# A change to a kernel

A Trainium2 kernel in raw Bass. Each change is traced through the code before it is run; then its result is given, and at the end why.

## The inputs

The reference program's inputs, by name, type and shape:

~~~text
L0_attn_a_x: float32 [32, 256, 128]
L0_attn_a_Wq: float32 [128, 128]
L0_attn_a_Wk: float32 [128, 128]
L0_attn_a_Wq2: float32 [128, 128]
L0_attn_a_Wk2: float32 [128, 128]
L0_attn_a_Wv: float32 [128, 128]
L0_attn_a_Wproj: float32 [128, 128]
L0_attn_b_W_charge: float32 [1, 128]
L0_attn_b_b_charge: float32 [1]
L0_attn_b_W_shell: float32 [64, 128]
L0_attn_b_b_shell: float32 [64]
L0_attn_b_omega: float32 [32, 64]
L0_attn_b_rff_bias: float32 [32]
L0_attn_b_W_combine: float32 [64, 320]
L0_attn_b_W_v: float32 [128, 128]
L0_attn_b_b_v: float32 [128]
L0_attn_b_W_out: float32 [128, 128]
L0_attn_b_b_out: float32 [128]
L0_attn_b_log_temp: float32 []
L0_ffn_centroids: float32 [8, 128]
L0_ffn_ln_g: float32 [128]
L0_ffn_ln_b: float32 [128]
L0_ffn_w1: float32 [8, 128, 512]
L0_ffn_b1: float32 [8, 512]
L0_ffn_w2: float32 [8, 512, 128]
L0_ffn_b2: float32 [8, 128]
~~~

## The kernel

This version passes the check below. Parts that the changes do not touch are left out, as marked.

~~~python
import math
from contextlib import ExitStack
import concourse.bass as bass
from concourse import mybir
F32 = mybir.dt.float32
BF16 = mybir.dt.bfloat16
I32 = mybir.dt.int32
U32 = mybir.dt.uint32
U16 = mybir.dt.uint16
ALU = mybir.AluOpType
ACT = mybir.ActivationFunctionType
AX = mybir.AxisListType
P = 128
D = 128
B, T = 32, 256
TOKENS = B * T
TILES = TOKENS // P
PER = T // P
H = 16
DH = D // H
# ... lines 21 to 24 left out
SLOTS = CAP // P
SHELL, RFF, ORDER = 64, 32, 4
NM = ORDER + 1
# ... lines 28 to 30 left out
PASSES = 8
CHUNKS = 8
CANDS = 15
# ... lines 34 to 37 left out
ROOM = 1
def wait_apart(eng, semaphore, value, passed):
    eng.wait_ge(semaphore, value)
    eng.sem_inc(passed, 1)
class Chain:
    def __init__(self, eng, sem):
        self.eng, self.sem, self.n = eng, sem, 0
# ... lines 45 to 50 left out
    def sem(name):
        used.append(nc.alloc_semaphore(name))
        return used[-1]
# ... lines 54 to 56 left out
def build(nc, d):
    with ExitStack() as whole:
# ... lines 59 to 97 left out
        norm_rows = nc.dram_tensor("norm_rows", (TOKENS, D), F32, kind="Internal").ap()
# ... lines 99 to 153 left out
def statistics(nc, sem, k, tag, twice=False):
    with ExitStack() as ctx:
        def sb(name, shape, dt=F32):
            return ctx.enter_context(nc.sbuf_tensor(f"{name}_{tag}", shape, dt))
# ... lines 158 to 197 left out
def attention_a(nc, sem, d, k):
# ... lines 199 to 207 left out
    with ExitStack() as ctx:
        def sb(name, shape, dt=F32):
            return ctx.enter_context(nc.sbuf_tensor(f"{name}_aa", shape, dt))
# ... lines 211 to 240 left out
        v_done = sem("aa_v_done")
# ... lines 242 to 255 left out
        y_done = sem("aa_y_done")
# ... lines 257 to 266 left out
        def at(n, count=1):
            return slice(n, n + count) if isinstance(n, int) else bass.ds(n, count)
        def later(g):
            return not isinstance(g, int) or g > 0
        with nc.Block() as block:
# ... lines 272 to 285 left out
                def add(g, t):
                    pool.wait_ge(terms_done, 3 * (PER * g + t + 1))
                    if later(g):
                        pool.wait_ge(turned, 2 * g)
                    pool.tensor_tensor(roped[:, t, :, :, :].rearrange("p s h e -> p (s h e)"), straight[:, t, :, :].rearrange("p s e -> p (s e)"),
                                       crossed[:, t, :, :].rearrange("p s e -> p (s e)"), ALU.add).then_inc(roped_done, 1)
# ... lines 292 to 299 left out
                def turn(g, par, more):
                    if more:
                        add(g + 1, 1)
                    for n in DIAGONAL:
                        mask(g, n)
                    if more >= 2:
                        add(g + 2, 0)
# ... lines 307 to 358 left out
                def turn(g, par, more):
                    copy_first(g, 0)
                    copy_first(g, 1)
                    if later(g):
                        copy_z(g - 1)
                    copy_first(g, 2)
                    if more:
                        spread_queries(g + 1, 1 - par, (0, 1))
                    copy_first(g, 3)
                    if more:
                        spread_queries(g + 1, 1 - par, (2, 3))
                    copy_first(g, 4)
                    if more:
                        copy_v(g + 1, 1 - par)
                        copy_keys(g + 1, 1 - par)
                    if more >= 2:
                        copy_xt(g + 2)
                    copy_first(g, 5)
                    if more >= 3:
                        normalise(g + 3)
# ... lines 379 to 381 left out
            def _(dve):
                dve.tensor_reduce(own[:], k["ident"][:].rearrange("p (r j e) -> p j r e", r=4, j=4), AX.XY, ALU.add).then_inc(own_done, 1)
                dve.wait_ge(weights, 128)
                def rotate(g, t):
# ... lines 386 to 391 left out
                    for a in range(2):
                        here, there = slice(a * DH // 2, (a + 1) * DH // 2), slice((1 - a) * DH // 2, (2 - a) * DH // 2)
# ... lines 394 to 404 left out
                def add_x(g):
                    dve.wait_ge(y_done, g + 1)
                    xs = k["x"][:, at(PER * g, PER), :]
# ... lines 408 to 416 left out
                def turn(g, par, more):
                    product(g, 0)
                    if more:
                        rotate(g + 1, 1)
                    product(g, 1)
                    product(g, 2)
                    if later(g):
                        add_x(g - 1)
                    product(g, 3)
                    product(g, 4)
                    product(g, 5)
                    if more >= 2:
                        rotate(g + 2, 0)
# ... lines 430 to 432 left out
            def _(pe):
                pe.wait_ge(weights, 128)
                def turn_xn(g):
# ... lines 436 to 438 left out
                    for t in range(PER):
                        mm = pe.transpose(p_misc[:, t * P:(t + 1) * P], xn[:, t, :], k["ident"][:])
                    mm.then_inc(xt_done, 1)
                def projection(g, t):
# ... lines 443 to 447 left out
                    for c in range(4):
                        mm = pe.matmul(p_turn[32 * c:32 * c + 32, :], xn_t[:, t * P + 32 * c:t * P + 32 * c + 32],
                                       w_qk[:].rearrange("p s q n e -> p (s q n e)"), start=True, stop=True)
                    mm.then_inc(proj_done, 1)
                def values(g):
# ... lines 453 to 455 left out
                    for t in range(PER):
                        for c in range(4):
                            mm = pe.matmul(p_misc[32 * c:32 * c + 32, T + t * P:T + (t + 1) * P],
                                           xn_t[:, t * P + 32 * c:t * P + 32 * c + 32], w_v[:], start=True, stop=True)
                    mm.then_inc(v_done, 1)
                def turn_side(g, side):
# ... lines 462 to 464 left out
                    for half in range(HALVES):
                        for t in range(PER):
                            at_col = (half * PER + t) * P
                            mm = pe.transpose(p_turn[:, at_col:at_col + P], roped[:, t, side, half, :], k["ident"][:])
                    mm.then_inc(turned, 1)
                def scores(g, par, n):
# ... lines 471 to 477 left out
                    for kind in range(KINDS):
                        for b in range(2):
                            rows = slice(32 * (2 * b + kind), 32 * (2 * b + kind) + 32)
# ... lines 481 to 486 left out
                def z(g, par, n):
# ... lines 488 to 496 left out
                    for b in range(2):
                        for c in range(4):
# ... lines 499 to 501 left out
                            mm = pe.matmul(p_z[32 * c:32 * c + 32, queries * P:(queries + 1) * P], v[par][:, keys, 32 * h:32 * h + 32],
                                           patt[n % LAG][:, b, c, :], start=begins, stop=ends)
                    mm.then_inc(z_done, 1)
                def output(g):
                    pe.wait_ge(z_copied, g + 1)
                    pe.wait_ge(xt_copied, min(g + 3, B) if isinstance(g, int) else g + 3)
                    for t in range(PER):
                        for c in range(4):
                            mm = pe.matmul(p_misc[32 * c:32 * c + 32, t * P:(t + 1) * P], z_t[:, t * P + 32 * c:t * P + 32 * c + 32],
                                           w_proj[:], start=True, stop=True)
                    mm.then_inc(y_done, 1)
# ... lines 513 to 553 left out
def normalise_for_experts(nc, sem, d, k, norm_rows, layer):
    tag = f"n{layer}"
    steps = TILES // GROUP
    NB = 4
    with ExitStack() as ctx:
        def sb(name, shape, dt=F32):
            return ctx.enter_context(nc.sbuf_tensor(f"{name}_{tag}", shape, dt))
# ... lines 561 to 563 left out
        statistics(nc, sem, k, tag, twice=True)
        norm = [sb(f"norm{i}", [P, GROUP, D]) for i in range(NB)]
        norm_t = [sb(f"norm_t{i}", [P, GROUP, P]) for i in range(2)]
        scores = k["scores"]
# ... lines 568 to 582 left out
        rows = norm_rows.rearrange("(n p) d -> p n d", p=P)
# ... lines 584 to 586 left out
        def at(n, count=1):
            return slice(n, n + count) if isinstance(n, int) else bass.ds(n, count)
        with nc.Block() as block:
            @block.sync
            def _(sp):
# ... lines 592 to 596 left out
                def turn(g, b, i):
                    sp.wait_ge(norm_done, GROUP * g + GROUP)
                    sp.dma_start(rows[:, at(GROUP * g, GROUP), :], norm[b][:]).then_inc(stored[b], 16)
                plan(sp, turn)
                for counter in stored:
                    sp.wait_ge(counter, ROOM + 16 * (steps // NB))
            @block.vector
            def _(dve):
                def turn(g, b, i):
                    dve.wait_ge(stored[b], ROOM + 16 * i)
                    dve.wait_ge(turned, g + 1)
                    for j in range(GROUP):
                        n = GROUP * g + j
                        dve.tensor_scalar(norm[b][:, j, :], k["x"][:, at(n), :].rearrange("p a e -> p (a e)"), k["rstd_2"][:, at(n)],
                                          k["shift_2"][:, at(n)], ALU.mult, ALU.add).then_inc(norm_done, 1)
                    if g >= NB:
                        place(g - NB, b)
# ... lines 614 to 621 left out
                dve.tensor_scalar(flip[:], scores[:].bitcast(I32), 31, -2**31, ALU.arith_shift_right, ALU.bitwise_or).then_inc(kept, 1)
                dve.wait_ge(kept, 1)
                dve.tensor_tensor(key[:], scores[:].bitcast(I32), flip[:], ALU.bitwise_xor).then_inc(kept, 1)
                dve.wait_ge(kept, 2)
                dve.tensor_scalar(flip[:], key[:], 16, 0xffff, ALU.arith_shift_right, ALU.bitwise_and).then_inc(kept, 1)
                dve.tensor_scalar(scores[:].bitcast(I32), key[:], 0xffff, None, ALU.bitwise_and).then_inc(kept, 1)
                dve.wait_ge(kept, 4)
                dve.tensor_copy(k["high_key"][:], flip[:]).then_inc(kept, 1)
                dve.tensor_copy(k["low_key"][:], scores[:].bitcast(I32)).then_inc(kept, 1)
            @block.tensor
            def _(pe):
                pe.wait_ge(k["norm_consts"], 16 * 3)
                def turn_rows(g, b):
                    pe.wait_ge(norm_done, GROUP * g + GROUP)
                    pe.wait_ge(copied, g + 1)
                    for j in range(GROUP):
                        mm = pe.transpose(p_t[b % 2][:, j * P:(j + 1) * P], norm[b % NB][:, j, :], k["ident"][:])
                    mm.then_inc(turned, 1)
                def turn_scores(g, par):
# ... lines 641 to 643 left out
                    pe.transpose(p_sct[g % NB][:, 0:P], sc_t[par][:], k["ident"][:]).then_inc(scores_turned, 1)
                turn_rows(0, 0)
                def turn(g, b, i):
                    if not isinstance(g, int) or g < steps - 1:
                        turn_rows(g + 1, b + 1)
                    pe.wait_ge(copied, g + 3)
                    pe.wait_ge(scores_copied, g + 1)
                    for j in range(GROUP):
                        mm = pe.matmul(p_sc[b % 2][32 * j:32 * j + 32, 0:P], k["cent"][:], norm_t[b % 2][:, j, :], start=True, stop=True)
                    mm.then_inc(scored, 1)
                    if g >= 2:
                        turn_scores(g - 2, b % 2)
# ... lines 656 to 661 left out
            def _(act):
                act.wait_ge(k["norm_consts"], 16 * 3)
                def turn(g, b, i):
                    act.wait_ge(turned, g + NB + 1)
                    act.wait_ge(scored, g + 1)
                    act.activation(norm_t[b % 2][:], p_t[b % 2][:, :].rearrange("p (j q) -> p j q", j=GROUP),
                                   ACT.Identity, bias=k["bias"][:, 0:1], scale=k["gain"][:, 0:1]).then_inc(copied, 1)
                    if g:
                        copy_scores(g - 1)
                def copy_scores(g):
                    act.wait_ge(scored, g + 3)
                    act.wait_ge(scores_turned, g + 1)
                    act.activation(sc_t[g % 2][:], p_sc[g % 2][:, 0:P], ACT.Identity).then_inc(scores_copied, 1)
                plan(act, turn)
                copy_scores(steps - 1)
def experts(nc, sem, d, k, norm_rows, ffn_rows, layer):
    tag = f"e{layer}"
    per = TILES // CHUNKS
    SPAN = TILES // 4
    HALF = PASSES // 2
    LOW, HIGH = 64, 16
    WIDE = 4
    with ExitStack() as ctx:
        def sb(name, shape, dt=F32):
            return ctx.enter_context(nc.sbuf_tensor(f"{name}_{tag}", shape, dt))
        def ps(name):
            return ctx.enter_context(nc.psum_tensor(f"{name}_{tag}", [P, 512], F32))
        digits, weight, before = k["digits"], k["weight"], k["before"]
# ... lines 690 to 700 left out
        passed = sb("passed", [P, CANDS])
# ... lines 702 to 737 left out
        rows = [sb(f"rows{i}", [P, SLOTS, D]) for i in range(2)]
# ... lines 739 to 747 left out
        p_y = [ps(f"p_y{i}") for i in range(2)]
        p_part = p_list[:, 2 * TILES:2 * TILES + LOW]
        p_idx = p_list[:, 2 * TILES + LOW:2 * TILES + LOW + 2 * SLOTS]
        x_done = sem(f"x_done_{tag}")
# ... lines 752 to 793 left out
        with nc.Block() as block:
            @block.sync
            def _(sp):
                def turn(e, par, half):
                    if isinstance(e, int) and e >= E:
                        return
                    at = bass.ds(e, 1) if not isinstance(e, int) else slice(e, e + 1)
                    w1_src = d["L0_ffn_w1"][at, :, :].rearrange("a p f -> (a p) f")
                    w2_src = d["L0_ffn_w2"][at, :, :].rearrange("a (p c) n -> (a p) c n", c=FC)
                    b1_src = d["L0_ffn_b1"][at, :].rearrange("a (p c) -> (a p) c", c=FC)
                    b2_src = d["L0_ffn_b2"][at, :].broadcast_to([P, D])
                    if not isinstance(e, int) or e > 1:
                        sp.wait_ge(y_copied, 2 * e - 2)
                    sp.dma_start(w1[par][:], w1_src).then_inc(wl[par], 16)
                    sp.dma_start(w2[par][:], w2_src).then_inc(wl[par], 16)
                    sp.dma_start(b1[par][:], b1_src).then_inc(wl[par], 16)
                    sp.dma_start(b2[par][:], b2_src).then_inc(wl[par], 16)
                plan(sp, turn)
            @block.vector
            def _(dve):
# ... lines 814 to 817 left out
                dve.tensor_copy(table[:], digits[:, HALF:PASSES, :, None].broadcast_to([P, HALF, CANDS, WIDE])).then_inc(sv, 1)
                dve.tensor_copy(first_cand[:], digits[:, HALF, :, None].broadcast_to([P, CANDS, WIDE])).then_inc(sv, 1)
# ... lines 820 to 822 left out
                    dve.tensor_reduce(fold[:, half, :, :], k["ident"][:].rearrange("p (c k h s) -> p h k s c", c=4, k=2, h=2)[:, half, :, :, :],
                                      AX.X, ALU.add).then_inc(sv, 1)
# ... lines 825 to 875 left out
                def turn(e, par, half):
# ... lines 877 to 887 left out
                    at = bass.ds(e, 1) if not isinstance(e, int) else slice(e, e + 1)
# ... lines 889 to 904 left out
                    for n in range(PASSES):
# ... lines 906 to 923 left out
                        if j > 1:
                            dve.wait_ge(prefixed, PREFIXES * e + (HALF - 2) * (n // HALF) + j - 1)
# ... lines 926 to 952 left out
            def _(pe):
                pe.wait_ge(consts, 16 * 6)
                pe.wait_ge(sv, SETUP)
                def turn(e, par, half):
# ... lines 957 to 959 left out
                    def turn_rows(h):
# ... lines 961 to 965 left out
                        for j in range(4):
                            mm = pe.transpose(p_t[:, j * P:(j + 1) * P], rows[par][:, 4 * h + j, :], k["ident"][:])
                        mm.then_inc(rt_done, 1)
# ... lines 969 to 975 left out
                    def down(t, c=c, par=par):
# ... lines 977 to 980 left out
                        for f in range(FC):
                            mm = pe.matmul(p_y[t // 4][:, (t % 4) * D:(t % 4 + 1) * D], hid[:, f, t * P:(t + 1) * P], w2[par][:, f, :],
                                           start=False, stop=(f == FC - 1))
                        if t % 4 == 3:
                            mm.then_inc(down_done, 1)
                    def list_chunk(l, n):
# ... lines 987 to 989 left out
                        for j in range(2 * per):
                            t = 2 * n * per + j
                            c = j % 4
                            mm = pe.matmul(p_part[32 * c:32 * c + 32, :], tile_of[:, :, :, t].rearrange("p k h -> p (k h)"),
                                           lane_of[:, t // per, :, t % per], start=(t < 4), stop=(t >= TILES - 4))
                        if n == CHUNKS // 2 - 1:
                            mm.then_inc(parts_done, 1)
                    def list_fold(l):
                        pe.wait_ge(parts_copied, l + 1)
                        for half in range(2):
                            mm = pe.matmul(p_idx[64 * half:64 * half + 64, :], quarters[:], fold[:, half, :, :].rearrange("p k s -> p (k s)"),
                                           start=True, stop=True)
                        mm.then_inc(listed, 1)
# ... lines 1003 to 1037 left out
                    for n in range(PASSES):
                        for q in range(TILES // SPAN):
                            if q % 2 == 0:
                                pe.wait_ge(reached, 2 * PASSES * e + 2 * n + q // 2 + 1)
                            mm = pe.matmul(p_cnt[:, 0:SPAN * CANDS], ones[:],
                                           reach[:, q // 2, :, (q % 2) * SPAN:(q % 2 + 1) * SPAN],
                                           start=(q == 0), stop=(q == TILES // SPAN - 1))
                        mm.then_inc(counted, 1)
# ... lines 1046 to 1062 left out
            def _(act):
                act.wait_ge(k["norm_consts"], 16 * 3)
                for n in range(TILES):
                    act.activation(k["x"][:, n, :], k["x"][:, n, :], ACT.Identity, bias=k["shift"][:, n:n + 1],
                                   scale=k["rstd_1"][:, n:n + 1]).then_inc(x_done, 1)
                def turn(e, par, half):
# ... lines 1069 to 1087 left out
                    def copy_y(h, c, par):
# ... lines 1089 to 1091 left out
                        act.activation(yb[par][:, 4 * h:4 * h + 4, :], p_y[h][:, :].rearrange("p (t n) -> p t n", n=D),
                                       ACT.Identity).then_inc(y_copied, 1)
# ... lines 1094 to 1104 left out
            def _(pool):
# ... lines 1106 to 1119 left out
                def turn(e, par, half):
                    _, lists, compute = does(e)
                    if compute and (not isinstance(e, int) or e > 2):
                        for h in range(2):
                            scatter(e - 3, 1 - par, half, h)
                    if lists:
                        gather(lists[0], 1 - par)
                    for l in lists[1:]:
                        gather(l, par)
                    if isinstance(e, int) and e == E + 1:
                        for h in range(2):
                            scatter(e - 2, par, half, h)
# ... lines 1132 to 1134 left out
def add_rows(nc, sem, k, rows_dram, out, layer):
# ... lines 1136 to 1138 left out
    with ExitStack() as ctx:
        buf = [ctx.enter_context(nc.sbuf_tensor(f"buf{i}_{tag}", [P, per, D], F32)) for i in range(4)]
# ... lines 1141 to 1144 left out
        rows = rows_dram.rearrange("(n p) d -> p n d", p=P)
        out_v = out.rearrange("b (t p) d -> p (b t) d", p=P) if out is not None else None
        with nc.Block() as block:
            @block.sync
            def _(sp):
                for g in range(steps):
                    if g >= 4:
                        sp.wait_ge(added, g - 3)
                    sp.dma_start(buf[g % 4][:], rows[:, g * per:(g + 1) * per, :]).then_inc(loaded[g % 4], 16)
# ... lines 1154 to 1170 left out
def attention_b(nc, sem, d, k):
    with ExitStack() as outer:
        def keep(name, shape, dt=F32):
            return outer.enter_context(nc.sbuf_tensor(f"{name}_ab", shape, dt))
        values = keep("values", [P, TILES, D])
        phases = keep("phases", [P, TILES, 2, RFF])
        powers = keep("powers", [P, TILES, NM])
        decay = k["decay"]
        features(nc, d, k, sem, values, phases, powers, decay)
        attend(nc, d, k, sem, values, phases, powers, decay)
def features(nc, d, k, sem, values, phases, powers, decay):
    W = FEAT + D
    TURN = 2 * PI
    steps = TILES // GROUP
    with ExitStack() as ctx:
        def sb(name, shape, dt=F32):
            return ctx.enter_context(nc.sbuf_tensor(f"{name}_fe", shape, dt))
# ... lines 1188 to 1197 left out
        a = [sb(f"a{i}", [P, GROUP, D]) for i in range(2)]
# ... lines 1199 to 1203 left out
        proj = sb("proj", [P, TILES, RFF])
        turns = sb("turns", [P, TILES, RFF])
        arg = sb("arg", [P, TILES, RFF])
        size = sb("size", [P, TILES, RFF])
# ... lines 1208 to 1225 left out
        def plan(eng, turn):
            with eng.Fori(0, steps // 2 - 1) as i:
# ... lines 1228 to 1231 left out
        def at(n, count=1):
            return slice(n, n + count) if isinstance(n, int) else bass.ds(n, count)
        with nc.Block() as block:
            @block.sync
            def _(sp):
                for counter in (*copied, *turned, *made, ss_done):
                    sp.sem_inc(counter, ROOM)
                sp.sem_inc(kept, ROOM + 4)
            @block.tensor
            def _(pe):
                pe.wait_ge(loaded, 16 * 18)
                pe.matmul(p_w[:, 0:RFF], w_shell[:], omega_t[:], start=True, stop=True).then_inc(product, 1)
                pe.matmul(p_w[:, RFF:2 * RFF], b_shell[:], omega_t[:], start=True, stop=True).then_inc(product, 1)
                pe.wait_ge(step, 2)
                def turn_rows(g, par, i):
                    pe.wait_ge(a_done, GROUP * g + GROUP)
                    pe.wait_ge(copied[par], ROOM + i)
                    for j in range(GROUP):
                        mm = pe.transpose(p_t[par][:, j * P:(j + 1) * P], a[par][:, j, :], k["ident"][:])
                    mm.then_inc(turned[par], 1)
                turn_rows(0, 0, 0)
                def turn(g, par, i, more):
                    if more:
                        turn_rows(g + 1, 1 - par, i + par)
                    pe.wait_ge(copied[par], ROOM + i + 1)
                    pe.wait_ge(kept, ROOM + 4 * g)
                    for j in range(GROUP):
                        mm = pe.matmul(p_f[par][j // 2][:, (j % 2) * 256:(j % 2) * 256 + W], a_t[par][:, j, :], w_all[:],
                                       start=True, stop=True)
                    mm.then_inc(made[par], 1)
                plan(pe, turn)
            @block.scalar
            def _(act):
# ... lines 1265 to 1270 left out
                def normalise(g, par, i):
                    act.wait_ge(turned[par], ROOM + i)
                    for j in range(GROUP):
                        n = GROUP * g + j
                        act.activation(a[par][:, j, :], k["x"][:, at(n), :].rearrange("p a e -> p (a e)"), ACT.Identity,
                                       bias=k["shift"][:, at(n)], scale=k["rstd"][:, at(n)]).then_inc(a_done, 1)
                normalise(0, 0, 0)
                def turn(g, par, i, more):
                    if more:
                        normalise(g + 1, 1 - par, i + par)
                    act.wait_ge(turned[par], ROOM + i + 1)
                    act.wait_ge(made[par], ROOM + i)
                    act.activation(a_t[par][:], p_t[par][:, :].rearrange("p (j q) -> p j q", j=GROUP),
                                   ACT.Identity).then_inc(copied[par], 1)
                plan(act, turn)
                act.wait_ge(ss_done, ROOM + steps)
                link(act.activation(length[:], ss[:], ACT.Sqrt))
                act.wait_ge(kept, ROOM + 4 + 4 * steps)
# ... lines 1289 to 1296 left out
            def _(dve):
                link = Chain(dve, step)
                dve.wait_ge(product, 2)
                link(dve.tensor_scalar(w_all[:, SHELL + 1:FEAT], p_w[:, 0:RFF], 1.0 / (2 * math.pi), None, ALU.mult))
                link(dve.tensor_scalar(b_all[:, SHELL + 1:FEAT], p_w[:, RFF:2 * RFF], 1.0 / (2 * math.pi), None, ALU.mult))
# ... lines 1302 to 1306 left out
                link(dve.reciprocal(small[5][:], small[4][:]))
                link(dve.tensor_scalar(decay[:], decay[:], small[5][:, 0:1], None, ALU.mult))
                def turn(g, par, i, more):
                    dve.wait_ge(made[par], ROOM + i + 1)
                    for half in range(2):
                        part = at(GROUP * g + 2 * half, 2)
                        src = p_f[par][half][:, :].rearrange("p (t w) -> p t w", t=2)
                        dve.tensor_tensor(feat[:, part, :], src[:, :, 0:FEAT],
                                          b_all[:, None, 0:FEAT].broadcast_to([P, 2, FEAT]), ALU.add).then_inc(kept, 1)
                        dve.tensor_tensor(values[:, part, :], src[:, :, FEAT:W],
                                          b_all[:, None, FEAT:W].broadcast_to([P, 2, D]), ALU.add).then_inc(kept, 1)
                    dve.wait_ge(kept, ROOM + 4 + 4 * g + 4)
                    shell = feat[:, at(GROUP * g, GROUP), 0:SHELL]
                    dve.wait_ge(ss_done, ROOM + g)
                    dve.tensor_tensor(sq[:], shell, shell, ALU.mult).then_inc(squared, 1)
                    dve.wait_ge(squared, g + 1)
                    dve.tensor_reduce(ss[:, at(GROUP * g, GROUP)], sq[:], AX.X, ALU.add).then_inc(ss_done, 1)
                plan(dve, turn)
                dve.wait_ge(ast, 5)
                link(dve.tensor_scalar(length[:], length[:], 1e-12, None, ALU.max))
                link(dve.reciprocal(ss[:], length[:]))
                for n in range(2):
                    part = slice(n * TILES // 2, (n + 1) * TILES // 2)
                    link(dve.tensor_tensor(proj[:, part, :], feat[:, part, SHELL + 1:FEAT],
                                           ss[:, part, None].broadcast_to([P, TILES // 2, RFF]), ALU.mult))
                    link(dve.tensor_tensor(proj[:, part, :], proj[:, part, :], b_rff[:, None, :].broadcast_to([P, TILES // 2, RFF]), ALU.add))
                    link(dve.tensor_scalar(turns[:, part, :], proj[:, part, :], ROUND, None, ALU.add))
                    link(dve.scalar_tensor_tensor(proj[:, part, :], turns[:, part, :], ROUND, proj[:, part, :], ALU.subtract, ALU.subtract))
                    dve.tensor_scalar(arg[:, part, :], proj[:, part, :], -0.5, 0.5, ALU.max, ALU.min).then_inc(arg_done, 1)
                dve.wait_ge(ast, 6)
                link(dve.memset(powers[:, :, 0], 1.0))
                for m in range(1, NM):
                    link(dve.tensor_tensor(powers[:, :, m], powers[:, :, m - 1], charge[:], ALU.mult))
                link(dve.tensor_tensor(powers[:], powers[:], c_mag[:, None, :].broadcast_to([P, TILES, NM]), ALU.mult))
def attend(nc, d, k, sem, values, phases, powers, decay):
    KC = 3
    with ExitStack() as ctx:
        def sb(name, shape, dt=F32):
            return ctx.enter_context(nc.sbuf_tensor(f"{name}_at", shape, dt))
        def ps(name):
            return ctx.enter_context(nc.psum_tensor(f"{name}_at", [P, 512], F32))
        w_comb = k["w_comb"]
        w_out = k["w_out"]
# ... lines 1350 to 1359 stand in the diff
        o_t = [sb(f"o_t{i}", [P, T]) for i in range(2)]
# ... lines 1361 to 1367 stand in the diff
        p_pt = ps("p_pt")
        p_o = ps("p_o")
        p_y = ps("p_y")
        loaded = k["b_consts"]
        padded = sem("at_padded")
        tp_done = sem("at_tp_done")
        v_done = sem("at_v_done")
        tpt_done = sem("at_tp_turned")
# ... lines 1376 to 1382 stand in the diff
        pt_done = sem("at_prob_turned")
        pt_copied = sem("at_prob_copied")
        o_done = sem("at_o_done")
        o_copied = sem("at_o_copied")
        y_done = sem("at_y_done")
        r_done = sem("at_mass_inverted")
        xb_done = sem("at_bias_added")
# ... lines 1390 to 1404 stand in the diff
            @block.sync
# ... lines 1406 to 1479 stand in the diff
                    for t in range(PER):
# ... lines 1481 to 1513 stand in the diff
                    act.wait_ge(r_done, g + 1)
                    for t in range(PER):
                        cols = slice(0, P) if t == 0 else slice(P, 384)
# ... lines 1517 to 1540 stand in the diff
                                             ALU.mult, ALU.max, top[par][:, 1:2]).then_inc(l_done, 1)
                    dve.wait_ge(l_done, 2 * PER + 2 * g + 2)
                    dve.tensor_scalar(ntop[par][:], top[par][:], -1.0, None, ALU.mult).then_inc(n_done, 1)
# ... lines 1544 to 1572 stand in the diff
    ws = [np.asarray(i[n]).T for n in ("L0_attn_a_Wq", "L0_attn_a_Wq2", "L0_attn_a_Wk", "L0_attn_a_Wk2")]
    out["w_qk"] = np.stack(ws, 1)
    out["w_v_t"] = np.asarray(i["L0_attn_a_Wv"]).T
    proj_t = np.asarray(i["L0_attn_a_Wproj"]).T.reshape(H // 4, 4, DH, D)
    out["w_proj_t"] = proj_t.transpose(1, 0, 2, 3).reshape(P, D)
    out["centroids_t"] = np.asarray(i["L0_ffn_centroids"]).T
    out["w_shell_t"] = np.asarray(i["L0_attn_b_W_shell"]).T
    out["w_charge_t"] = np.asarray(i["L0_attn_b_W_charge"]).T
    out["w_vb_t"] = np.asarray(i["L0_attn_b_W_v"]).T
    out["w_out_t"] = np.asarray(i["L0_attn_b_W_out"]).T
    out["omega_t"] = np.asarray(i["L0_attn_b_omega"]).T
    out["b_shell_wide"] = np.repeat(np.asarray(i["L0_attn_b_b_shell"])[:, None], P, 1)
    comb = np.zeros((3 * P, P), np.float32)
    comb[:NM * 2 * RFF, :64] = np.asarray(i["L0_attn_b_W_combine"]).T
    out["w_comb_pad"] = comb.reshape(3, P, P).transpose(1, 0, 2)
    return {n: np.ascontiguousarray(a) for n, a in out.items()}
def _constants():
    import numpy as np
    bfloat16 = mybir.dt.np(BF16)
    c = {"c_ident": np.eye(P, dtype=np.float32)}
    inv = 1.0 / 10000.0 ** (np.arange(0, DH, 2, dtype=np.float32) / np.float32(DH))
    freqs = np.outer(np.arange(T, dtype=np.float32), inv.astype(np.float32)).astype(np.float32)
    cos, sin = (f(freqs).astype(np.float32).reshape(PER, P, DH // 2).transpose(1, 0, 2) for f in (np.cos, np.sin))
    c["c_rope"] = np.stack([np.concatenate([cos, cos], -1), np.concatenate([-sin, sin], -1)], 2)
# ... lines 1597 to 1612 left out
    q, m = np.arange(P)[:, None], np.arange(T)[None, :]
# ... lines 1614 to 1616 left out
    scale = math.sqrt(2.0 / (2 * RFF)) * math.sqrt(math.exp(-0.5))
    mags = [math.sqrt(1.0 / math.factorial(m) + 1e-10) * scale for m in range(NM)]
# ... lines 1619 to 1623 left out
def kernel(**inputs):
# ... lines 1625 to 1634 left out
    handles["out"] = nc.dram_tensor("out", (B, T, D), F32, kind="ExternalOutput").ap()
# ... lines 1636 to 1638 left out
~~~

## The check

Each version is built for the chip and then run in the instruction-level simulator with its race detector on. The run must end, and the outputs must be finite and agree with the reference within bounds. A version can fail by a data race, a semaphore race, a deadlock, NaN or inf, wrong values, a read of memory that it has not written, or a refusal by the build. The simulator fills memory that was never written with NaN and refuses most reads of bytes that still belong to an earlier tile. The race detector takes semaphore waits and drains, with what follows from them, as order. Queue order serves between TensorE's matmuls and transposes, except in the row-tile case below; on another engine it does not order a compute instruction's write after an earlier compute instruction's read, whatever the distance. It also counts as data races, when nothing orders them, two engines on one PSUM bank and 32-partition quadrant, reads included; two matmuls from different row tiles of one tiling mode into one bank and quadrant; and two Pool instructions in which different Q7 cores both read or both write the same 16 partitions, the cores being counted from each operand's start partition. A wait on an engine's compute instruction covers its earlier compute instructions. Most reads of SBUF or PSUM bytes last written under another tensor's name are refused, padding included.

## Change 1, to the kernel above

~~~diff
--- before.py
+++ after.py
@@ -1350,10 +1350,10 @@
         b_out = k["b_out"]
         bar = k["bar"]
         ident_b = k["ident_b"]
-        tp = [sb(f"tp{i}", [P, PER, KC * P]) for i in range(2)]
+        tp = [sb(f"tp{i}", [P, PER, KC * P]) for i in range(4)]
         tp_t = [sb(f"tp_t{i}", [P, KC, T]) for i in range(2)]
-        phi_t = [sb(f"phi_t{i}", [P, T]) for i in range(2)]
-        v = [sb(f"v{i}", [P, PER, D]) for i in range(2)]
+        phi_t = sb("phi_t", [P, T])
+        v = [sb(f"v{i}", [P, PER, D]) for i in range(4)]
         logit = [sb(f"logit{i}", [P, 384]) for i in range(2)]
         prob = [sb(f"prob{i}", [P, 384]) for i in range(2)]
         prob_t = [sb(f"prob_t{i}", [P, 384]) for i in range(2)]
@@ -1361,7 +1361,7 @@
         top = [sb(f"top{i}", [P, PER]) for i in range(2)]
         ntop = [sb(f"ntop{i}", [P, PER]) for i in range(2)]
         mass = [sb(f"mass{i}", [P, PER]) for i in range(2)]
-        rmass = [sb(f"rmass{i}", [P, PER]) for i in range(2)]
+        rmass = [sb(f"rmass{i}", [P, PER]) for i in range(4)]
         p_tp = [ps(f"p_tp{i}") for i in range(2)]
         p_phi = ps("p_phi")
         p_s = [ps(f"p_s{i}") for i in range(2)]
@@ -1376,7 +1376,7 @@
         tpt_copied = sem("at_tp_copied")
         phi_done = sem("at_phi_done")
         phi_copied = sem("at_phi_copied")
-        s_done = sem("at_scores_done")
+        s_done = [sem(f"at_scores_done{i}") for i in range(2)]
         l_done = sem("at_logits_done")
         n_done = sem("at_ntop_done")
         e_done = sem("at_exp_done")
@@ -1390,15 +1390,17 @@
         x_done = sem("at_x_added")
         passed = sem("at_passed")
         measured = sem("at_x_measured")
+        PAIRS = B // 2
+        HALF = P // 2
         def plan(eng, turn):
             turn(0, 0)
-            with eng.Fori(0, (B - 4) // 2) as i:
+            with eng.Fori(0, (PAIRS - 4) // 2) as i:
                 turn(2 * i + 1, 1)
                 turn(2 * i + 2, 0)
-            for g in range(B - 3, B):
-                turn(g, g % 2)
-        def there(g):
-            return not isinstance(g, int) or 0 <= g < B
+            for q in range(PAIRS - 3, PAIRS):
+                turn(q, q % 2)
+        def there(q):
+            return not isinstance(q, int) or 0 <= q < PAIRS
         def at(n, count=1):
             return slice(n, n + count) if isinstance(n, int) else bass.ds(n, count)
         with nc.Block() as block:
@@ -1406,74 +1408,88 @@
             def _(sp):
                 for counter in (tpt_copied, phi_copied, pt_copied, o_copied):
                     sp.sem_inc(counter, ROOM)
-                for counter in (tpt_done, l_done, x_done, pt_done, y_done, s_done):
-                    sp.sem_inc(counter, 2 * PER)
-                for counter in (o_done, r_done):
-                    sp.sem_inc(counter, 2)
+                for counter in (l_done, x_done, pt_done, y_done, o_done):
+                    sp.sem_inc(counter, 4)
+                sp.sem_inc(tpt_done, 4 * PER)
+                sp.sem_inc(r_done, 2)
+                for counter in s_done:
+                    sp.sem_inc(counter, 1)
             @block.gpsimd
             def _(pool):
                 pool.wait_ge(loaded, 16 * 18)
-                for par in range(2):
-                    pool.memset(tp[par][:, :, NM * 2 * RFF:KC * P], 0.0).then_inc(padded, 1)
-                pool.wait_ge(padded, 2)
-                def products(g, par):
+                for buffer in tp:
+                    pool.memset(buffer[:, :, NM * 2 * RFF:KC * P], 0.0).then_inc(padded, 1)
+                pool.wait_ge(padded, 4)
+                def products(g, room):
                     pool.wait_ge(tpt_done, PER * (g + 1))
                     for t in range(PER):
                         tile = at(PER * g + t)
-                        pool.tensor_tensor(tp[par][:, t, 0:NM * 2 * RFF].rearrange("p (m f) -> p m f", m=NM),
+                        pool.tensor_tensor(tp[room][:, t, 0:NM * 2 * RFF].rearrange("p (m f) -> p m f", m=NM),
                                            phases[:, tile, :, :].rearrange("p a b c -> p a (b c)").broadcast_to([P, NM, 2 * RFF]),
                                            powers[:, tile, :].rearrange("p a m -> p m a").broadcast_to([P, NM, 2 * RFF]),
                                            ALU.mult).then_inc(tp_done, 1)
-                def values_and_bias(g, par):
+                def values_and_bias(g, room):
                     pool.wait_ge(o_done, g + 1)
-                    pool.tensor_copy(v[par][:], values[:, at(PER * g, PER), :]).then_inc(v_done, 1)
+                    pool.tensor_copy(v[room][:], values[:, at(PER * g, PER), :]).then_inc(v_done, 1)
                     pool.tensor_tensor(k["x"][:, at(PER * g, PER), :], k["x"][:, at(PER * g, PER), :],
                                        b_out[:, None, :].broadcast_to([P, PER, D]), ALU.add).then_inc(xb_done, 1)
-                products(0, 0)
-                products(1, 1)
-                values_and_bias(0, 0)
-                def turn(g, par):
-                    if there(g + 2):
-                        products(g + 2, par)
-                    if there(g + 1):
-                        values_and_bias(g + 1, 1 - par)
+                for g in range(4):
+                    products(g, g)
+                for g in range(2):
+                    values_and_bias(g, g)
+                def turn(q, par):
+                    for i in range(2):
+                        if there(q + 2):
+                            products(2 * q + 4 + i, 2 * par + i)
+                    for i in range(2):
+                        if there(q + 1):
+                            values_and_bias(2 * q + 2 + i, 2 * (1 - par) + i)
                 plan(pool, turn)
             @block.tensor
             def _(pe):
                 pe.wait_ge(loaded, 16 * 18)
-                def turn_products(g, par):
+                def turn_products(g, room):
                     for t in range(PER):
                         pe.wait_ge(tp_done, PER * g + t + 1)
                         pe.wait_ge(tpt_copied, ROOM + PER * g)
                         for c in range(KC):
-                            mm = pe.transpose(p_tp[t][:, c * P:(c + 1) * P], tp[par][:, t, c * P:(c + 1) * P], k["ident"][:])
+                            mm = pe.transpose(p_tp[t][:, c * P:(c + 1) * P], tp[room][:, t, c * P:(c + 1) * P], k["ident"][:])
                         mm.then_inc(tpt_done, 1)
-                def combine(g, par):
-                    pe.wait_ge(tpt_copied, ROOM + PER * g + PER)
-                    pe.wait_ge(phi_copied, ROOM + g)
+                def combine(q):
+                    pe.wait_ge(tpt_copied, ROOM + 2 * PER * q + 2 * PER)
+                    pe.wait_ge(phi_copied, ROOM + q)
                     for c in range(KC):
-                        mm = pe.matmul(p_phi[:, 0:T], w_comb[:, c, :], tp_t[par][:, c, :], start=(c == 0), stop=(c == KC - 1))
-                    mm.then_inc(phi_done, 1)
-                def scores(g, par):
-                    pe.wait_ge(phi_copied, ROOM + g + 1)
-                    pe.wait_ge(l_done, 2 * g + 2)
-                    pe.matmul(p_s[par][:, 0:P], phi_t[par][:, 0:P], phi_t[par][:, 0:P], start=True, stop=False)
-                    pe.matmul(p_s[par][:, 0:P], ident_b[:], bar[:], start=False, stop=True)
-                    pe.matmul(p_s[par][:, P:2 * P], phi_t[par][:, P:T], phi_t[par][:, 0:P], start=True, stop=True)
-                    pe.matmul(p_s[par][:, 2 * P:3 * P], phi_t[par][:, P:T], phi_t[par][:, P:T], start=True, stop=False)
-                    pe.matmul(p_s[par][:, 2 * P:3 * P], ident_b[:], bar[:], start=False, stop=True).then_inc(s_done, 1)
-                def turn_probs(g, par):
+                        for i in range(2):
+                            mm = pe.matmul(p_phi[HALF * i:HALF * i + HALF, 0:T], w_comb[:, c, 0:HALF], tp_t[i][:, c, :],
+                                           start=(c == 0), stop=(c == KC - 1))
+                            if c == KC - 1:
+                                mm.then_inc(phi_done, 1)
+                def scores(q):
+                    pe.wait_ge(phi_copied, ROOM + q + 1)
+                    pe.wait_ge(l_done, 4 * q + 4)
+                    rows = [phi_t[HALF * i:HALF * i + HALF, :] for i in range(2)]
+                    for i in range(2):
+                        pe.matmul(p_s[i][:, 0:P], rows[i][:, 0:P], rows[i][:, 0:P], start=True, stop=False)
+                    for i in range(2):
+                        pe.matmul(p_s[i][:, 0:P], ident_b[:], bar[:], start=False, stop=True)
+                    for i in range(2):
+                        pe.matmul(p_s[i][:, P:2 * P], rows[i][:, P:T], rows[i][:, 0:P], start=True, stop=True)
+                    for i in range(2):
+                        pe.matmul(p_s[i][:, 2 * P:3 * P], rows[i][:, P:T], rows[i][:, P:T], start=True, stop=False)
+                    for i in range(2):
+                        pe.matmul(p_s[i][:, 2 * P:3 * P], ident_b[:], bar[:], start=False, stop=True).then_inc(s_done[i], 1)
+                def turn_probs(g, i):
                     pe.wait_ge(e_done, 2 * g + 2)
                     pe.wait_ge(pt_copied, ROOM + g)
                     for c in range(3):
-                        mm = pe.transpose(p_pt[:, c * P:(c + 1) * P], prob[par][:, c * P:(c + 1) * P], k["ident"][:])
+                        mm = pe.transpose(p_pt[:, c * P:(c + 1) * P], prob[i][:, c * P:(c + 1) * P], k["ident"][:])
                     mm.then_inc(pt_done, 1)
-                def mix(g, par):
+                def mix(g, i, room):
                     pe.wait_ge(pt_copied, ROOM + g + 1)
                     pe.wait_ge(v_done, g + 1)
                     pe.wait_ge(o_copied, ROOM + g)
-                    pe.matmul(p_o[:, 0:T], v[par][:, 0, :], prob_t[par][:, 0:T], start=True, stop=False)
-                    pe.matmul(p_o[:, P:T], v[par][:, 1, :], prob_t[par][:, T:384], start=False, stop=True).then_inc(o_done, 1)
+                    pe.matmul(p_o[:, 0:T], v[room][:, 0, :], prob_t[i][:, 0:T], start=True, stop=False)
+                    pe.matmul(p_o[:, P:T], v[room][:, 1, :], prob_t[i][:, T:384], start=False, stop=True).then_inc(o_done, 1)
                 def output(g, par):
                     pe.wait_ge(o_copied, ROOM + g + 1)
                     pe.wait_ge(x_done, 2 * PER + 2 * g)
@@ -1481,33 +1497,43 @@
                         mm = pe.matmul(p_y[:, t * D:(t + 1) * D], o_t[par][:, t * P:(t + 1) * P], w_out[:], start=True, stop=True)
                     mm.then_inc(y_done, 1)
                 turn_products(0, 0)
-                combine(0, 0)
                 turn_products(1, 1)
-                scores(0, 0)
-                def turn(g, par):
-                    if there(g + 1):
-                        combine(g + 1, 1 - par)
-                    if there(g + 2):
-                        turn_products(g + 2, par)
-                    turn_probs(g, par)
-                    if there(g + 1):
-                        scores(g + 1, 1 - par)
-                    if there(g - 1):
-                        output(g - 1, 1 - par)
-                    mix(g, par)
+                combine(0)
+                turn_products(2, 2)
+                scores(0)
+                turn_products(3, 3)
+                def turn(q, par):
+                    if there(q + 1):
+                        combine(q + 1)
+                    turn_probs(2 * q, 0)
+                    if there(q - 1):
+                        output(2 * q - 2, 0)
+                    if there(q + 2):
+                        turn_products(2 * q + 4, 2 * par)
+                    if there(q + 1):
+                        scores(q + 1)
+                    turn_probs(2 * q + 1, 1)
+                    mix(2 * q, 0, 2 * par)
+                    if there(q + 2):
+                        turn_products(2 * q + 5, 2 * par + 1)
+                    if there(q - 1):
+                        output(2 * q - 1, 1)
+                    mix(2 * q + 1, 1, 2 * par + 1)
                 plan(pe, turn)
+                output(B - 2, 0)
                 output(B - 1, 1)
             @block.scalar
             def _(act):
-                def copy_products(g, par):
+                def copy_products(g, i):
                     for t in range(PER):
-                        act.wait_ge(tpt_done, PER * (g + 2) + t + 1)
-                        act.activation(tp_t[par][:, :, t * P:(t + 1) * P], p_tp[t][:, 0:KC * P].rearrange("p (c q) -> p c q", c=KC),
+                        act.wait_ge(tpt_done, 4 * PER + PER * g + t + 1)
+                        act.activation(tp_t[i][:, :, t * P:(t + 1) * P], p_tp[t][:, 0:KC * P].rearrange("p (c q) -> p c q", c=KC),
                                        ACT.Identity).then_inc(tpt_copied, 1)
-                def copy_phi(g, par):
-                    act.wait_ge(phi_done, g + 1)
-                    act.wait_ge(s_done, 2 * PER - 2 + g + 1)
-                    act.activation(phi_t[par][:], p_phi[:, 0:T], ACT.Identity).then_inc(phi_copied, 1)
+                def copy_phi(q):
+                    act.wait_ge(phi_done, 2 * q + 2)
+                    for i in range(2):
+                        act.wait_ge(s_done[i], q + 1)
+                    act.activation(phi_t[:], p_phi[:, 0:T], ACT.Identity).then_inc(phi_copied, 1)
                 def exponentials(g, par):
                     act.wait_ge(n_done, g + 1)
                     act.wait_ge(pt_done, 2 * PER - 2 + g + 1)
@@ -1517,24 +1543,31 @@
                         act.activation(prob[par][:, cols], logit[par][:, cols], ACT.Exp, bias=ntop[par][:, t:t + 1],
                                        accum_out=mass[par][:, t:t + 1]).then_inc(e_done, 1)
                 def copy_o(g, par):
-                    act.wait_ge(o_done, g + 3)
+                    act.wait_ge(o_done, g + 5)
                     act.wait_ge(y_done, 2 * PER - 2 + g + 1)
                     act.activation(o_t[par][:], p_o[:, 0:T], ACT.Identity).then_inc(o_copied, 1)
                 copy_products(0, 0)
-                copy_phi(0, 0)
                 copy_products(1, 1)
-                def turn(g, par):
-                    exponentials(g, par)
-                    if there(g + 1):
-                        copy_phi(g + 1, 1 - par)
-                    if there(g + 2):
-                        copy_products(g + 2, par)
-                    copy_o(g, par)
+                copy_phi(0)
+                copy_products(2, 0)
+                copy_products(3, 1)
+                def turn(q, par):
+                    exponentials(2 * q, 0)
+                    exponentials(2 * q + 1, 1)
+                    if there(q + 1):
+                        copy_phi(q + 1)
+                    if there(q + 2):
+                        copy_products(2 * q + 4, 0)
+                    copy_o(2 * q, 0)
+                    if there(q + 2):
+                        copy_products(2 * q + 5, 1)
+                    copy_o(2 * q + 1, 1)
                 plan(act, turn)
             @block.vector
             def _(dve):
-                def logits(g, par):
-                    wait_apart(dve, s_done, 2 * PER + g + 1, passed)
+                def logits(q, par):
+                    g = 2 * q + par
+                    wait_apart(dve, s_done[par], q + 2, passed)
                     dve.tensor_tensor_reduce(logit[par][:, 0:P], p_s[par][:, 0:P], decay[:, P:T], 1.0, -3.0e38,
                                              ALU.mult, ALU.max, top[par][:, 0:1]).then_inc(l_done, 1)
                     dve.tensor_tensor_reduce(logit[par][:, P:384], p_s[par][:, P:384], decay[:], 1.0, -3.0e38,
@@ -1544,29 +1577,39 @@
                 def copy_probs(g, par):
                     dve.wait_ge(pt_done, 2 * PER + g + 1)
                     dve.tensor_copy(prob_t[par][:], p_pt[:, 0:384]).then_inc(pt_copied, 1)
-                def add(g, par):
+                def invert(g, i, room):
                     dve.wait_ge(e_done, 2 * g + 2)
-                    dve.reciprocal(rmass[par][:], mass[par][:]).then_inc(r_done, 1)
+                    dve.reciprocal(rmass[room][:], mass[i][:]).then_inc(r_done, 1)
+                def add(g, room):
                     dve.wait_ge(y_done, 2 * PER + g + 1)
                     dve.wait_ge(r_done, g + 3)
                     dve.wait_ge(xb_done, g + 1)
                     for t in range(PER):
                         xs = k["x"][:, at(PER * g + t), :].rearrange("p a e -> p (a e)")
-                        dve.scalar_tensor_tensor(xs, p_y[:, t * D:(t + 1) * D], rmass[par][:, t:t + 1], xs,
+                        dve.scalar_tensor_tensor(xs, p_y[:, t * D:(t + 1) * D], rmass[room][:, t:t + 1], xs,
                                                  ALU.mult, ALU.add).then_inc(x_done, 1)
                     for t in range(PER):
                         dve.wait_ge(x_done, 2 * PER + 2 * g + t + 1)
                         dve.bn_stats(k["halves"][:, at(PER * g + t), :].rearrange("p a s -> p (a s)"),
                                      k["x"][:, at(PER * g + t), :].rearrange("p a e -> p (a e)")).then_inc(measured, 1)
-                logits(0, 0)
-                def turn(g, par):
-                    copy_probs(g, par)
-                    if there(g + 1):
-                        logits(g + 1, 1 - par)
-                    if there(g - 1):
-                        add(g - 1, 1 - par)
+                for i in range(2):
+                    logits(0, i)
+                def turn(q, par):
+                    copy_probs(2 * q, 0)
+                    invert(2 * q, 0, 2 * par)
+                    if there(q - 1):
+                        add(2 * q - 2, 2 * (1 - par))
+                    if there(q + 1):
+                        logits(q + 1, 0)
+                    copy_probs(2 * q + 1, 1)
+                    invert(2 * q + 1, 1, 2 * par + 1)
+                    if there(q + 1):
+                        logits(q + 1, 1)
+                    if there(q - 1):
+                        add(2 * q - 1, 2 * (1 - par) + 1)
                 plan(dve, turn)
-                add(B - 1, 1)
+                add(B - 2, 2)
+                add(B - 1, 3)
 def _layouts(i):
     import numpy as np
     out = {}
~~~

### Trace

1. Hunks in order.
- Buffers: `tp`, `v` and `rmass` go from 2 to 4; `phi_t` becomes one tensor.
- `s_done` becomes two semaphores.
- `plan` and `there` run over `PAIRS` = 16; `HALF` = 64.
- sync: new starting counts (`tpt_done` 8, `o_done` 4, `s_done` 1 each).
- gpsimd: rooms 0 to 3, two batches per turn.
- tensor: `combine` uses two 64-column tiles of `p_phi`; `scores` uses two 64-row tiles, one per `p_s` bank; new issue order.
- scalar: `copy_phi(q)` copies both halves; `copy_o` threshold is g+5.
- vector: `logits(q, par)`; `add` is split into `invert` and `add`.

2. Loop range. `turn(0, 0)`, then `Fori(0, 6)` gives q = 1..12, then 13, 14, 15 with parities 1, 0, 1. In the loop `there` is true, and the largest q+2 is 14. At q = 14 the q+2 work drops out; at q = 15 the q+1 work does too. Batches 0..31 are each covered once. `output(30)`, `output(31)` and the last two adds follow, rooms 2 and 3, matching pair 15 with par 1.

3. `tp` reuse. `pool.wait_ge(tpt_done, PER * (g + 1))` is 2g+2. The last reader of room g%4 is `turn_products(g-4)`, finishing at 8 + 2(g-4) + 2 = 2g+2. Equal. For g = 0..3 the wait is at most 8, the starting count. The tail columns are zeroed in all four buffers, and `padded` is waited to 4.

4. `p_tp` and `tp_t`. Transposes of g wait for `tpt_copied` ROOM+2g, so every copy of g-1 is done. Could `copy_products(2q+4, 0)` overwrite `tp_t[0]` before `combine(q+1)` reads it? ACT runs `copy_phi(q+1)` first, with `act.wait_ge(phi_done, 2 * q + 2)` taken at q+1, which is 2q+4. Each combine raises `phi_done` by two, so combine(q+1) is complete. At the start `copy_phi(0)` stands before `copy_products(2, 0)`. Closed.

5. `combine` in PSUM. The two groups are interleaved in one bank, each with `start=(c == 0)`. The Trainium skill's PSUM page says first_mm clears the bank only over the 32-partition quadrants written, and that groups in different quadrants are independent. Group 0 has quadrants 0 and 1, group 1 has 2 and 3. These are column tiles of one full row tile, so the row-tile rule does not apply. `w_comb[:, c, 0:HALF]` holds all 64 filled columns. All 128 rows of `p_phi[:, 0:T]` are written, so the `phi_t` copy meets no unwritten bytes.

6. `scores`. Operands start at partitions 0 and 64, both legal. The row tile at 0 writes only `p_s[0]`, the tile at 64 only `p_s[1]`. Could the `ident_b` matmul, K = 128, race with the K = 64 matmul into its bank? It spans all the rows, so it is not another row tile of the 64-row mode; the check's same-mode rule is not met, and the Trainium skill's TensorE page has matmuls complete in program order. Within each bank the group at columns 0:128 ends before the next `start=True`, and 256:384 likewise starts and stops in order. No open partial sum loses its bits. The old rows 64..127 of each product came from zero columns of `w_comb`, so contracting over 64 gives the same score.

7. One `phi_t`. `copy_phi(q)` waits for both `s_done[i]` at q+1: start 1 plus scores(0..q-1). Both halves of the old data are read by then. `scores(q)` waits for `phi_copied` ROOM+q+1. DVE waits `s_done[par]` at q+2, exactly scores(q). `s_done[0]` rises while PE may still write `p_s[1]`, but DVE then reads only `p_s[0]`. The next scores wait for `l_done` 4q+4, equal to 4 + 2(2q-1) + 2, so all reads are finished. No bank conflict.

8. `logit`, `top`, `ntop`. Does a wait order DVE's overwrites after earlier reads, its own included? Before `logits(q+1, 0)` DVE runs `invert(2q)` with `e_done` 4q+2: exponentials(2q) have read `logit[0]` and `ntop[0]`, and they waited for `n_done`, so the DVE read of `top[0]` is finished. For `logits(q+1, 1)` scores(q+1) is issued before `turn_probs(2q+1, 1)`, so `s_done[1]` alone would not cover exponentials(2q+1). `invert(2q+1)` stands before it on DVE and waits for `e_done` 4q+4. Closed by that line.

9. `mass`, `rmass`. ACT's `r_done` g+1 equals 2 + (g-2) + 1, so invert(g-2) has read `mass`. Room g%4 was read by add(g-4), on DVE itself; for g = 2q that add ran in turn q-1, and its `x_done` waits before `bn_stats` cover both reads. `add` waits for `r_done` g+3, the inverse of g.

10. `prob`, `prob_t`, `v`, `p_o`, `o_t`, `p_y`. exponentials(g) wait for `pt_done` g+3, which is turn_probs(g-2). Turn_probs(2q+2) is issued after mix(2q), and turn_probs(2q+3) after mix(2q+1), so DVE's `pt_done` wait covers the last reads of `prob_t`. `v` waits for `o_done` g+1 = 4 + (g-4) + 1, mix(g-4). `copy_o` waits g+5 = 4+g+1. mix(g) waits for `o_copied` ROOM+g. `o_t` waits for `y_done` g+3, output(g-2). output(g) waits for `x_done` 4+2g, add(g-1). Each matches.

11. Deadlock, first trips. PE: products 0, 1; combine(0); products 2; scores(0); products 3. ACT: copies 0, 1; copy_phi(0); copies 2, 3. Each wait is met by an item already reached. Turn 0: combine(1) needs `tpt_copied` ROOM+8, which is copy 3. turn_products(4) needs Pool's products(4), waiting for `tpt_done` 10, turn_products(0). scores(1) needs copy_phi(1), after exponentials(0) and (1), which need only the two opening logits. mix(0) then lets ACT run copy_o(0), and copy_products(5) meets turn_products(5) after mix(0).

12. Middle trip q = 7. output(12) needs copy_o(12), ACT's turn 6, and add(11), last of DVE's turn 6. DVE does copy_probs(14), invert(14), add(12), which needs output(12), issued by PE before scores(8). logits(8, 0) then needs scores(8), which needs copy_phi(8) after exponentials(15); their inputs are logits(7, 1), turn_probs(13) and invert(13), all of turn 6. mix(15) needs copy_probs(15), then copy_o(14), which needs mix(14) and output(12). output(13) needs add(12). add(13) closes the turn. No cycle. At q = 15 only outputs 28, 29 and the probs, mixes and adds remain; the tail outputs 30 and 31 need copy_o(30), copy_o(31) and adds 29, 30, each reached.

13. Semaphore races. Sync's single increments come first in effect: the first kernel increment of each shared counter depends on a wait that needs the starting count (scores(0) needs `l_done` 4, copy_phi(0) needs `s_done` 1). After that each counter has one incrementing engine in order, and the wait for both `phi_done` increments is on their total.

14. Space. Growth is 6144 (`tp`) + 2048 (`v`) - 1024 (`phi_t`) + 16 bytes per partition. `features` alone holds four 8192-byte tensors plus `feat` in its scope, closed before `attend`, whose own buffers come to about 35 KB. PSUM stays at eight banks.

15. Weighing. No fault was found. The riskiest new access is `logits(q+1, 1)` overwriting `logit[1]` and `top[1]`, closed by `dve.wait_ge(e_done, 2 * g + 2)` in `invert(2q+1)`. Some doubt remains over how the detector treats a 64-row tile followed by a full-array matmul in one bank. The forecast is a pass.

Verdict before the run: it passes the check (chance of passing: 85 in 100).

### Result

The version passed the check. It also gave the right result on a Trainium2 chip.

## Why change 1 passed

A near version deadlocked:

~~~text
DeadlockException: Deadlock detected!
simulate(): machine quiescent with 10 timeline(s) still parked — deadlock:
  Core 0: ACT waits for DVE, DVE waits for PE, PE waits for ACT.
  The program has branches, so an instruction said to be still to come may never run.
  Core 0: ACT is stuck at I-8476 (Activation, kernel.py:1543): at_mass_inverted (Sem134) is 2 and must be >= 3. DVE I-8703 (Reciprocal, kernel.py:1582) would add 1, but comes 2 instructions after I-8695, where DVE is stuck; 11 more instructions would add to it.
[cut]
~~~

From that version to this one:

~~~diff
--- before.py
+++ after.py
@@ -1362,5 +1362,5 @@
         ntop = [sb(f"ntop{i}", [P, PER]) for i in range(2)]
         mass = [sb(f"mass{i}", [P, PER]) for i in range(2)]
-        rmass = [sb(f"rmass{i}", [P, PER]) for i in range(2)]
+        rmass = [sb(f"rmass{i}", [P, PER]) for i in range(4)]
         p_tp = [ps(f"p_tp{i}") for i in range(2)]
         p_phi = ps("p_phi")
@@ -1578,7 +1578,8 @@
                     dve.wait_ge(pt_done, 2 * PER + g + 1)
                     dve.tensor_copy(prob_t[par][:], p_pt[:, 0:384]).then_inc(pt_copied, 1)
-                def add(g, par):
+                def invert(g, i, room):
                     dve.wait_ge(e_done, 2 * g + 2)
-                    dve.reciprocal(rmass[par][:], mass[par][:]).then_inc(r_done, 1)
+                    dve.reciprocal(rmass[room][:], mass[i][:]).then_inc(r_done, 1)
+                def add(g, room):
                     dve.wait_ge(y_done, 2 * PER + g + 1)
                     dve.wait_ge(r_done, g + 3)
@@ -1586,5 +1587,5 @@
                     for t in range(PER):
                         xs = k["x"][:, at(PER * g + t), :].rearrange("p a e -> p (a e)")
-                        dve.scalar_tensor_tensor(xs, p_y[:, t * D:(t + 1) * D], rmass[par][:, t:t + 1], xs,
+                        dve.scalar_tensor_tensor(xs, p_y[:, t * D:(t + 1) * D], rmass[room][:, t:t + 1], xs,
                                                  ALU.mult, ALU.add).then_inc(x_done, 1)
                     for t in range(PER):
@@ -1596,16 +1597,18 @@
                 def turn(q, par):
                     copy_probs(2 * q, 0)
+                    invert(2 * q, 0, 2 * par)
                     if there(q - 1):
-                        add(2 * q - 2, 0)
+                        add(2 * q - 2, 2 * (1 - par))
                     if there(q + 1):
                         logits(q + 1, 0)
                     copy_probs(2 * q + 1, 1)
+                    invert(2 * q + 1, 1, 2 * par + 1)
                     if there(q + 1):
                         logits(q + 1, 1)
                     if there(q - 1):
-                        add(2 * q - 1, 1)
+                        add(2 * q - 1, 2 * (1 - par) + 1)
                 plan(dve, turn)
-                add(B - 2, 0)
-                add(B - 1, 1)
+                add(B - 2, 2)
+                add(B - 1, 3)
 def _layouts(i):
     import numpy as np
~~~

The tightest new place is the return of `mass`. `exponentials(g)` waits for `r_done` at g+1, which is the starting 2 plus the reciprocals of batches 0 to g-2. In turn q, `exponentials(2q)` therefore needs the reciprocal of batch 2q-2. This version issues it one DVE turn earlier, in `invert(2 * q, 0, 2 * par)`.

The near version kept the reciprocal inside `add`, and `add(2 * q - 2, 0)` stood behind `copy_probs(2 * q, 0)` in the same turn. That copy needs `turn_probs(2q, 0)`, which needs `e_done` from `exponentials(2q)`, so the three engines wait in a ring. The first such trip is q = 1: `exponentials(2)` needs 3 and only the starting 2 is there. The message says exactly that, and places the Reciprocal I-8703 behind the stuck I-8695, likely `copy_probs(2)`.

The rule comes from the code: an in-order queue must not place an increment behind work that depends on the waiter.

Inverting early means `invert(2q)` comes before `add(2q-2)` has read its `rmass`. The four rooms keep those two apart. In the kernel before the change, `add(g - 1, 1 - par)` closed DVE's turn g, ahead of the `copy_probs` of batch g+1 that depends on `exponentials(g+1)`.

The trace in hindsight. The forecast was right. Step 12 decided it: it places `invert(13)` in turn 6, before `exponentials(15)` of turn 7, and step 9 recounts the `r_done` threshold correctly.

Step 8 is false in "`s_done[1]` alone would not cover exponentials(2q+1)". `scores(q+1)` waits for `phi_copied` at ROOM+q+2, raised by `copy_phi(q+1)`, which ACT issues after both exponentials, so `s_done[1]` does cover them. The line in `invert` is sufficient but not the only cover. Step 15 consequently ranks that overwrite as riskiest; the near version's run points to the `r_done` ring.

The pass settles step 15's doubt for the detector: the 64-row tiles followed by a full-array matmul in the same bank were accepted. The correct chip run shows no harm there.

To carry over. When a loop is regrouped from single items to pairs, recount each buffer-return semaphore across engine queues: the increment must stand ahead of any work on its own queue that depends on the waiter. If moving it earlier puts a new write before an older value's last read, count the rooms again.
